# A change to a kernel

A Trainium2 kernel in raw Bass. Each change is traced through the code before it is run; then its result is given, and at the end why.

## The inputs

From the reference program:

~~~python
kernel_name = 'mk_flamingo_gated_d1_seqx_r2_091c78'
~~~

The reference program's inputs, by name, type and shape:

~~~text
x: float32 [16, 256, 512]
ctx_1024: float32 [16, 256, 512]
g_xattn: float32 [1]
g_ffn: float32 [1]
L0_xattn_Wq: float32 [512, 512]
L0_xattn_Wk: float32 [512, 512]
L0_xattn_Wv: float32 [512, 512]
L0_xattn_Wo: float32 [512, 512]
L0_xattn_bo: float32 [512]
L0_ffn_router_w: float32 [512, 8]
L0_ffn_w_gate: float32 [8, 512, 256]
L0_ffn_w_up: float32 [8, 512, 256]
L0_ffn_w_down: float32 [8, 256, 512]
L0_ffn_ws_gate: float32 [512, 512]
L0_ffn_ws_up: float32 [512, 512]
L0_ffn_ws_down: float32 [512, 512]
~~~

## The kernel

This version passes the check below. Parts that the changes do not touch are left out, as marked.

~~~python
from contextlib import ExitStack
from typing import Callable, NamedTuple
import concourse.bass as bass
from concourse import mybir
F32 = mybir.dt.float32
F32R = mybir.dt.float32r
F16 = mybir.dt.float16
BF16 = mybir.dt.bfloat16
I32 = mybir.dt.int32
ALU = mybir.AluOpType
ACT = mybir.ActivationFunctionType
AX = mybir.AxisListType
P = 128
B, S, D = 16, 256, 512
H = 16
DH = D // H
C = D // P
JH = P // DH
T = S // P
SCALE = float(DH) ** -0.5
EPS = 1e-5
E, F, TOP = 8, 256, 6
NE = E + 2
NEG = -3.0e38
BLK = 512
BT = BLK // P
FC = F // P
RSQRT_MAGIC = float(0x5F3759DF)
DMA = 16
HATS = 4
class At:
    def __init__(self, r, step, k):
        self.r, self.step, self.k = r, step, k
    def __add__(self, k):
        return At(self.r, self.step, self.k + k)
    def parity(self):
        return self.k % 2
    def over(self, n):
        return At(self.r, self.step // n, self.k // n)
    def times(self, c, plus=0):
        fixed = c * self.k + plus
        return fixed if isinstance(self.r, int) else self.r * (c * self.step) + fixed
def wait(eng, sem, value):
    if not isinstance(value, int) or value > 0:
        eng.wait_ge(sem, value)
def row(view, index):
    v = index.times(1)
    if isinstance(v, int):
        return view[v]
    names = ["o", "p", "t", "d"][: len(view.shape)]
    rest = " ".join(names[2:])
    return view[bass.ds(v, 1)].rearrange(f"o p {rest} -> (o p) {rest}")
def newton_rsqrt(pool, chain, passed, count, y, hv, a, made):
    STEPS = 3
# ... lines 55 to 83 left out
    xt_done: object
    c_lo_made: object
    max_made: object
    pt_lo_made: object
    pv_done: object
    early_free: object
class Engines(NamedTuple):
    sync: Callable
    gpsimd: Callable
    scalar: Callable
    vector: Callable
    tensor: Callable
def gated_block(nc, x, ctx_t, g_xattn, g_ffn, wq_t, wk_t, wv_t, wo_t, bo, router, w_gate, w_up, w_down, out):
    with ExitStack() as ctx:
        def sb(name, shape, dt=F32):
            return ctx.enter_context(nc.sbuf_tensor(name, shape, dt))
        ident = sb("ident", [P, P])
        gates, tanh_gates = sb("gates", [P, 2]), sb("tanh_gates", [P, 2])
        x1 = nc.dram_tensor("x1_between", [B * S, D], F32, kind="Internal").ap()
        x1t = nc.dram_tensor("x1_hat_t", [HATS, P, C, S], F32, kind="Internal").ap()
        done = Attended(*(ctx.enter_context(nc.semaphore(n)) for n in Attended._fields))
        with ExitStack() as memory:
            attention_block = attention(nc, ctx, memory, x, ctx_t, g_xattn, g_ffn, wq_t, wk_t, wv_t, wo_t, bo, x1, x1t, done,
                                        ident, gates, tanh_gates)
        start, second = experts(nc, ctx, x1, x1t, done, router, w_gate, w_up, w_down, out, ident, tanh_gates)
        first = attention_block(start)
        with nc.Block() as block:
            @block.sync
            def _(sp):
                first.sync(sp)
                second.sync(sp)
            @block.gpsimd
            def _(pool):
                first.gpsimd(pool)
                second.gpsimd(pool)
            @block.scalar
            def _(act):
                first.scalar(act)
                second.scalar(act)
            @block.vector
            def _(dve):
                first.vector(dve)
                second.vector(dve)
            @block.tensor
            def _(pe):
                first.tensor(pe)
                second.tensor(pe)
def attention(nc, ctx, memory, x, ctx_t, g_xattn, g_ffn, wq_t, wk_t, wv_t, wo_t, bo, x1, x1t, done, ident, gates, tanh_gates):
    def sb(name, shape, dt=F32):
        return memory.enter_context(nc.sbuf_tensor(name, shape, dt))
    def psum(name, shape):
        return memory.enter_context(nc.psum_tensor(name, shape, F32))
    def sem(name):
        return ctx.enter_context(nc.semaphore(name))
    WQ, WK, WV, WO = range(4)
    RAW_ORDER = (WK, WQ, WV, WO)
    HD = D // 2
    N_RAW = len(RAW_ORDER) * 2
    x_hat, x_hat_t = sb("x_hat", [P, T, D]), sb("x_hat_t", [P, C, S])
    x_in = sb("x_in", [P, T, D])
    c_in = sb("c_in", [P, C, S])
    w_parts = [[sb(f"w_{n}{mat}", [P, C, D], F32R) for n in ("hi", "lo")] for mat in (WQ, WK, WV)]
    c_hi, c_lo = sb("c_hi", [P, C, S], F32R), sb("c_lo", [P, C, S], F32R)
    q_hi, q_lo = sb("q_hi", [P, C, S], F32R), sb("q_lo", [P, C, S], F32R)
    k_hi, k_lo = sb("k_hi", [P, C, S], F32R), sb("k_lo", [P, C, S], F32R)
    def stacks(i):
        return sb(f"q_stack{i}", [P, H, S], F32R), sb(f"k_stack{i}", [P, H, S], F32R)
    even = stacks(0)
    v_parts = [sb("v_parts0", [P, T, 3, D], BF16)]
    v_rest = sb("v_rest", [P, D])
    w_parts.append([sb(f"w_{n}{WO}", [P, C, D], F32R) for n in ("hi", "lo")])
    v_parts.append(sb("v_parts1", [P, T, 3, D], BF16))
    t_hi, t_lo = sb("t_hi", [P, C, S], F32R), sb("t_lo", [P, C, S], F32R)
    with ExitStack() as weights_first:
        raw = [weights_first.enter_context(nc.sbuf_tensor(f"raw{n}", [P, C, HD], F32))[:] for n in range(N_RAW)]
    odd = stacks(1)
    q_stack, k_stack = zip(even, odd)
    def w_of(part, mat):
        return w_parts[mat][part][:]
    RING = 4
    probs = [sb(f"probs{i}", [P, 3 * P]) for i in range(RING)]
    pt_hi = [sb(f"pt_hi{i}", [P, 3 * P], F16) for i in range(2)]
    pt_lo = [sb(f"pt_lo{i}", [P, 3 * P], F16) for i in range(2)]
    Y_LATE = 2
    y = sb("y", [P, Y_LATE + 1, T, D // 2])
    y_sum = sb("y_sum", [P, T * JH, DH])
    mask = sb("mask", [P, 2 * P])
    bias = sb("bias", [P, D])
    x_res = sb("x_res", [P, T, D])
    neg_max = sb("neg_max", [P, H, T])
    row_sum = sb("row_sum", [P, H, T])
    row_inv = sb("row_inv", [P, JH, T])
    stats, mv = sb("stats", [P, T, 6]), sb("mv", [P, T, 2])
    var_eps, shifted = sb("var_eps", [P, T]), sb("shifted", [P, T], I32)
    half_var, rstd, newton = sb("half_var", [P, T]), sb("rstd", [P, T]), sb("newton", [P, T])
    stats2, mv2 = sb("stats2", [P, 6]), sb("mv2", [P, 2])
    var_eps2, shifted2 = sb("var_eps2", [P, 1]), sb("shifted2", [P, 1], I32)
    half_var2, rstd2, newton2 = sb("half_var2", [P, 1]), sb("rstd2", [P, 1]), sb("newton2", [P, 1])
    offset2 = sb("offset2", [P, 1])
    bank = [psum(f"bank{i}", [P, D]) for i in range(2)]
    sc_ps = [psum(f"scores{i}", [P, T, S]) for i in range(2)]
    pt_ps = [psum(f"probs_t{i}", [P, D]) for i in range(2)]
    y_ps = [psum(f"y{i}", [P, T, JH, 2, DH]) for i in range(2)]
    x1_stored, x1t_stored, x1_made, x_hat_made, hat_t_made, scores_done, o_done, v_done = done[:8]
    q_done, xt_done, c_lo_made, max_made, pt_lo_made, pv_done, early_free = done[8:]
    row_chain, guess2_made, pool_chain2 = sem("row_chain"), sem("guess2_made"), sem("pool_chain2")
    rstd2_made, offset2_made, hat_loaded = sem("rstd2_made"), sem("offset2_made"), sem("hat_loaded")
    raw_loaded = [sem(f"raw_loaded{i}") for i in range(2 * C)]
    small_loaded = sem("small_loaded")
    x_loaded, c_loaded, res_loaded = sem("x_loaded"), sem("c_loaded"), sem("res_loaded")
    stacked = [[sem(f"stacked{i}_{j}") for j in range(JH)] for i in range(2)]
    ident_made, mask_made, bias_made = sem("ident_made"), sem("mask_made"), sem("bias_made")
    pool_chain, rstd_made, v3_made = sem("pool_chain"), sem("rstd_made"), sem("v3_made")
    res_made = sem("res_made")
    pool_passed, dve_passed, sp_passed = sem("pool_passed"), sem("dve_passed"), sem("sp_passed")
    w_hi_made, tanh_made, c_hi_made = sem("w_hi_made"), sem("tanh_made"), sem("c_hi_made")
    xt_hi_made, q_hi_made, k_hi_made = sem("xt_hi_made"), sem("q_hi_made"), sem("k_hi_made")
    v1_made, v2_made, yt_hi_made = sem("v1_made"), sem("v2_made"), sem("yt_hi_made")
    probs_made, pt_hi_made = sem("probs_made"), sem("pt_hi_made")
    w_lo_made, guess_made, norm_chain = sem("w_lo_made"), sem("guess_made"), sem("norm_chain")
    xn_made, group_chain = sem("xn_made"), sem("group_chain")
    xt_lo_made, q_lo_made, k_lo_made = sem("xt_lo_made"), sem("q_lo_made"), sem("k_lo_made")
    v_rest_made, yt_lo_made = sem("v_rest_made"), sem("yt_lo_made")
    y_made = sem("y_made")
    k_done, yt_done, pt_done = sem("k_done"), sem("yt_done"), sem("pt_done")
    x_v = x.rearrange("(b t p) d -> b p t d", p=P, t=T)
    x1_v = x1.rearrange("(b t p) d -> b p t d", p=P, t=T)
    c_v = ctx_t.rearrange("(c p) (b t) -> b p c t", p=P, b=B)
    w_v = [w.rearrange("(c p) o -> p c o", p=P) for w in (wq_t, wk_t, wv_t, wo_t)]
    STACK_DMAS = 2 * 3
    PAIR = 2
    def iterations(eng, run):
        for i in range(-1, B + 1):
            run(At(0, 2, i))
    def has(i, ahead):
        return not isinstance(i.r, int) or 0 <= i.k + ahead < B
    def lagging(i, s, lag):
        back = s < lag
        if not has(i, -back):
            return None
        return i + (-1 if back else 0), (s - lag) % H
    TR_LAG, PV_LAG = 2, 4
    GROUP_LAG = PV_LAG + JH
    BANK_A, BANK_B = 0, 1
    K_SLOTS, K_EVAC = (0, 1, 2, 3), (2, 4)
    X_SLOTS, X_EVAC, X_BANKS = (0, 2), (1, 3), (BANK_B, BANK_A)
    Q_SLOTS, Q_EVAC = (4, 5, 6, 7), (6, 8)
    V_SLOTS, V_EVAC, V_SPLIT = ((8, 9), (10, 11)), (10, 12), (11, 13)
    Y_SLOTS, Y_EVAC, Y_BANKS = (8, 10), (9, 11), (BANK_B, BANK_A)
    O_SLOTS, O_EVAC = ((12, 13), (14, 15)), (14, 15)
    LN_SLOT, C_SLOT, XN_SLOT = 5, 12, 13
    RES_SLOT, MOMENTS_SLOT, STD_SLOT, HAT_SLOT = 6, 3, 4, 6
    HAT_FIRST, HAT_T_SLOT = 4, H - C
    def hat_tile(i):
        k = i.k - HAT_FIRST
        return k if 0 <= k < HATS * T else None
    def is_last(i):
        return isinstance(i.r, int) and i.k == B - 1
    def is_end(i):
        return isinstance(i.r, int) and i.k == B
    def phase(i):
        return i.k - (B - 2)
    def weights_at(i, s):
        return {0: (2, 3), 3: (4, 5), 7: (6, 7)}.get(s, ()) if isinstance(i.r, int) and i.k == -1 else ()
    def build(start):
        def sync(sp):
            sp.dma_start(c_in[:], c_v[0]).then_inc(c_loaded, DMA)
            sp.dma_start(x_in[:], x_v[0]).then_inc(x_loaded, DMA)
            for n in range(N_RAW):
                src = w_v[RAW_ORDER[n // 2]][:, :, (n % 2) * HD:(n % 2 + 1) * HD]
                sp.dma_start(raw[n], src).then_inc(raw_loaded[n], DMA)
                if n == 1:
                    sp.dma_start(gates[:, 0:1], g_xattn.partition_broadcast(P)).then_inc(small_loaded, DMA)
                    sp.dma_start(gates[:, 1:2], g_ffn.partition_broadcast(P)).then_inc(small_loaded, DMA)
                    sp.dma_start(bias[:], bo.partition_broadcast(P)).then_inc(small_loaded, DMA)
            sp.wait_ge(c_lo_made, 1)
            sp.dma_start(c_in[:], c_v[1]).then_inc(c_loaded, DMA)
            def stack(dst, j, group, src):
                lo, hi = group * DH, (group + 1) * DH
                return sp.dma_start(dst[lo:hi, j:H:JH, :].bitcast(F32), src[j * DH:(j + 1) * DH].bitcast(F32))
            def rows_again(k):
                b, t = k // T, k % T
                sp.wait_ge(x1_stored, DMA * (b + 1))
                wait(sp, hat_t_made, C * (k - 1))
                sp.dma_start(x_hat[:, t, :], x1_v[b][:, t, :]).then_inc(hat_loaded, DMA)
            def store_hat(b):
                sp.wait_ge(hat_t_made, C * T * (b + 1))
                sp.dma_start(x1t[b], x_hat_t[:]).then_inc(x1t_stored, DMA)
            def run(i):
                n, o, ln, far = i + 1, i + -1, i + 2, i + 3
                par = n.parity()
                k = hat_tile(i + -1)
                if k is not None and k % T == T - 1:
                    store_hat(k // T)
                if hat_tile(i) is not None:
                    rows_again(hat_tile(i))
                if has(i, -1):
                    wait(sp, x1_stored, o.times(DMA))
                    sp.dma_start(x_res[:], row(x_v, o)).then_inc(res_loaded, DMA)
                if is_last(i):
                    for j in range(JH):
                        sp.wait_ge(stacked[1][j], B // 2 * STACK_DMAS * DMA)
                    sp.wait_ge(v_done, T * B)
                    sp.wait_ge(scores_done, H * (B - 1))
                    sp.sem_inc(early_free, 1)
                if phase(i) in (0, 2):
                    start.sync(sp, phase(i), 0)
                if has(i, 2):
                    sp.wait_ge(xt_done, ln.times(T))
                    sp.dma_start(x_in[:], row(x_v, ln)).then_inc(x_loaded, DMA)
                if has(i, 1):
                    if isinstance(i.r, int) and i.k == 0:
                        sp.wait_ge(w_lo_made, N_RAW)
                    wait(sp, scores_done, n.times(H, -H))
                    sp.sem_inc(sp_passed, 1)
                    sp.wait_ge(k_lo_made, n.times(2, 2))
                    for j in range(JH):
                        stack(k_stack[par], j, 0, k_hi).then_inc(stacked[par][j], DMA)
                        stack(k_stack[par], j, 1, k_hi).then_inc(stacked[par][j], DMA)
                        stack(k_stack[par], j, 2, k_lo).then_inc(stacked[par][j], DMA)
                if phase(i) == 0:
                    start.sync(sp, phase(i), 1)
                if has(i, 1):
                    sp.wait_ge(q_lo_made, n.times(2, 2))
                    for j in range(JH):
                        stack(q_stack[par], j, 0, q_hi).then_inc(stacked[par][j], DMA)
                        stack(q_stack[par], j, 1, q_lo).then_inc(stacked[par][j], DMA)
                        stack(q_stack[par], j, 2, q_hi).then_inc(stacked[par][j], DMA)
                if phase(i) == 0:
                    start.sync(sp, phase(i), 2)
                if has(i, 3):
                    sp.wait_ge(c_lo_made, far.times(1))
                    sp.dma_start(c_in[:], row(c_v, far)).then_inc(c_loaded, DMA)
                if has(i, -1):
                    sp.wait_ge(x1_made, o.times(T, T))
                    sp.dma_start(row(x1_v, o), x_res[:]).then_inc(x1_stored, DMA)
            iterations(sp, run)
        def gpsimd(pool):
            pool.memset(ident[:], 0.0).then_inc(pool_chain, 1)
            pool.memset(mask[:], 0.0).then_inc(pool_chain, 1)
            pool.wait_ge(pool_chain, 2)
            pool.affine_select(out=ident[:], in_=ident[:], compare_op=ALU.not_equal, fill=1.0, base=0,
                               pattern=[[-1, P]], channel_multiplier=1).then_inc(ident_made, 1)
            pool.affine_select(out=mask[:, P:], in_=mask[:, P:], compare_op=ALU.is_ge, fill=NEG, base=0,
                               pattern=[[-1, P]], channel_multiplier=1).then_inc(mask_made, 1)
            NEWTON, ROW_NEWTON = 11, 12
            def inverse_std(ln):
                pool.wait_ge(guess_made, ln.times(1, 1))
                first = 2 + NEWTON * ln.k
                base = 0 if isinstance(ln.r, int) else ln.r * (NEWTON * ln.step)
                newton_rsqrt(pool, pool_chain, pool_passed, [first, base], rstd[:], half_var[:], newton[:], rstd_made)
            def row_inverse_std(k):
                pool.wait_ge(guess2_made, k + 1)
                newton_rsqrt(pool, pool_chain2, pool_passed, [ROW_NEWTON * k, 0], rstd2[:], half_var2[:], newton2[:], rstd2_made)
                pool.wait_ge(rstd2_made, k + 1)
                pool.tensor_tensor(offset2[:], mv2[:, 0:1], rstd2[:], ALU.mult).then_inc(pool_chain2, 1)
                pool.wait_ge(pool_chain2, ROW_NEWTON * (k + 1))
                pool.tensor_scalar(offset2[:], offset2[:], -1.0, None, ALU.mult).then_inc(offset2_made, 1)
            def context_lo(n):
                pool.wait_ge(c_hi_made, n.times(1, 1))
                pool.tensor_tensor(c_lo[:], c_in[:], c_hi[:].bitcast(F32), ALU.subtract).then_inc(c_lo_made, 1)
            def run(i):
                n, o, ln = i + 1, i + -1, i + 2
                for s in range(H):
                    if s in V_SPLIT and has(i, 1):
                        t, parts = V_SPLIT.index(s), v_parts[n.parity()]
                        pool.wait_ge(v2_made, n.times(T, t + 1))
                        pool.tensor_tensor(parts[:, t, 2, :], v_rest[:], parts[:, t, 1, :], ALU.subtract).then_inc(v3_made, 1)
                    if s == C_SLOT and has(i, 2):
                        context_lo(ln)
                    if s == RES_SLOT and has(i, -1):
                        pool.wait_ge(res_loaded, o.times(DMA, DMA))
                        for t in range(T):
                            pool.tensor_tensor(x_res[:, t, :], x_res[:, t, :], bias[:], ALU.add).then_inc(res_made, 1)
                    if s == LN_SLOT and has(i, 2):
                        inverse_std(ln)
                    if s == STD_SLOT and hat_tile(i) is not None:
                        row_inverse_std(hat_tile(i))
                    if phase(i) >= 0:
                        start.gpsimd(pool, phase(i), s)
            context_lo(At(0, 2, 0))
            inverse_std(At(0, 2, 0))
            pool.wait_ge(small_loaded, 3 * DMA)
            pool.wait_ge(tanh_made, 1)
            pool.tensor_scalar(bias[:], bias[:], tanh_gates[:, 0:1], None, ALU.mult).then_inc(bias_made, 1)
            pool.wait_ge(bias_made, 1)
            iterations(pool, run)
        def scalar(act):
            def context_hi(n):
                act.wait_ge(c_loaded, n.times(DMA, DMA))
                wait(act, v_done, n.times(T))
                act.copy(c_hi[:], c_in[:]).then_inc(c_hi_made, 1)
            context_hi(At(0, 2, 0))
            def weights_hi(n):
                act.wait_ge(raw_loaded[n], DMA)
                act.copy(w_of(0, RAW_ORDER[n // 2])[:, :, (n % 2) * HD:(n % 2 + 1) * HD], raw[n]).then_inc(w_hi_made, 1)
            weights_hi(0)
            weights_hi(1)
            act.wait_ge(small_loaded, 3 * DMA)
            act.activation(tanh_gates[:], gates[:], ACT.Tanh).then_inc(tanh_made, 1)
            def rows_hi(t, b, made):
                act.copy(t_hi[:, :, t * P:(t + 1) * P], bank[b][:].rearrange("p (c t) -> p c t", c=C)).then_inc(made, 1)
            def normalise_rows(k):
                act.wait_ge(offset2_made, k + 1)
                act.activation(x_hat[:, k % T, :], x_hat[:, k % T, :], ACT.Identity, bias=offset2[:],
                               scale=rstd2[:]).then_inc(x_hat_made, 1)
            def keep_hat(k, c, src):
                wait(act, x1t_stored, DMA * (k // T))
                act.copy(x_hat_t[:, c, k % T * P:(k % T + 1) * P], src).then_inc(hat_t_made, 1)
            def run(i):
                n, o, ln = i + 1, i + -1, i + 2
                for s in range(H):
                    if has(i, 1):
# ... lines 397 to 402 left out
                        if s in V_SPLIT:
                            t, parts = V_SPLIT.index(s), v_parts[n.parity()]
                            act.wait_ge(v_rest_made, n.times(T, t + 1))
                            act.copy(parts[:, t, 1, :], v_rest[:]).then_inc(v2_made, 1)
                        if s in X_EVAC:
# ... lines 408 to 438 left out
                    if has(i, 0):
# ... lines 440 to 443 left out
                        act.activation(p[:, P:], p[:, P:], ACT.Exp, bias=neg_max[:, s, 1:2],
                                       scale=-1.0, accum_out=row_sum[:, s, 1:2]).then_inc(probs_made, 1)
                    if s == C_SLOT and has(i, 2):
                        context_hi(ln)
                    for m in weights_at(i, s):
# ... lines 449 to 454 left out
        def vector(dve):
            NORM_STEPS = 2 * T + 2
            PER_GROUP = 2
# ... lines 458 to 475 left out
            def normalise(ln):
                dve.wait_ge(rstd_made, ln.times(1, 1))
                for t in range(T):
                    dve.tensor_scalar(x_in[:, t, :], x_in[:, t, :], mv[:, t, 0:1], rstd[:, t:t + 1],
                                      ALU.subtract, ALU.mult).then_inc(xn_made, 1)
            statistics(At(0, 2, 0))
            def weights_lo(n):
                dve.wait_ge(w_hi_made, n + 1)
                hi, lo = (w_of(k, RAW_ORDER[n // 2])[:, :, (n % 2) * HD:(n % 2 + 1) * HD] for k in range(2))
                dve.tensor_tensor(lo, raw[n], hi.bitcast(F32), ALU.subtract).then_inc(w_lo_made, 1)
            weights_lo(0)
            weights_lo(1)
            normalise(At(0, 2, 0))
            dve.wait_ge(mask_made, 1)
            def rows_lo(t, b, made):
                part = slice(t * P, (t + 1) * P)
                dve.tensor_tensor(t_lo[:, :, part], bank[b][:].rearrange("p (c t) -> p c t", c=C),
                                  t_hi[:, :, part].bitcast(F32), ALU.subtract).then_inc(made, 1)
            def close_group(b, g):
                steps = PER_GROUP * (H // JH)
                first, heads = PER_GROUP * g, slice(JH * g, JH * (g + 1))
                dve.wait_ge(pv_done, b.times(H, JH * (g + 1)))
                if g in (0, 2):
                    wait(dve, yt_done, b.times(T, -T if g == 0 else 0))
                dve.reciprocal(row_inv[:], row_sum[:, heads, :]).then_inc(group_chain, 1)
                dve.tensor_reduce(y_sum[:], y_ps[g % 2][:].rearrange("p t h x d -> p (t h) d x"), AX.X,
                                  ALU.add).then_inc(group_chain, 1)
                dve.wait_ge(group_chain, b.times(steps, first + PER_GROUP))
                part, at = (b.parity(), g * P) if g < 2 else (Y_LATE, (g - 2) * P)
                dve.tensor_tensor(y[:, part, :, at:at + P].rearrange("p t (h d) -> p t h d", d=DH),
                                  y_sum[:].rearrange("p (t h) d -> p t h d", t=T),
                                  row_inv[:].rearrange("p h t -> p t h").unsqueeze(3).to_broadcast([P, T, JH, DH]),
                                  ALU.mult).then_inc(y_made, 1)
            def residual(o, t):
                dve.wait_ge(o_done, o.times(T, t + 1))
                dve.wait_ge(res_made, o.times(T, t + 1))
                dve.scalar_tensor_tensor(out=x_res[:, t, :], in0=bank[t][:], scalar=tanh_gates[:, 0:1],
                                         in1=x_res[:, t, :], op0=ALU.mult, op1=ALU.add).then_inc(x1_made, 1)
            ROW_STEPS = 4
            def row_moments(k):
                dve.wait_ge(hat_loaded, DMA * (k + 1))
                dve.bn_stats(stats2[:], x_hat[:, k % T, :]).then_inc(row_chain, 1)
                dve.wait_ge(row_chain, ROW_STEPS * k + 1)
                wait(dve, x_hat_made, k)
                dve.bn_aggr(mv2[:], stats2[:]).then_inc(row_chain, 1)
                dve.wait_ge(row_chain, ROW_STEPS * k + 2)
                dve.tensor_scalar(var_eps2[:], mv2[:, 1:2], EPS, None, ALU.add).then_inc(row_chain, 1)
                dve.wait_ge(row_chain, ROW_STEPS * k + 3)
                dve.tensor_scalar(shifted2[:], var_eps2[:].bitcast(I32), 1, None,
                                  ALU.logical_shift_right).then_inc(row_chain, 1)
                dve.tensor_scalar(half_var2[:], var_eps2[:], -0.5, None, ALU.mult)
                dve.wait_ge(row_chain, ROW_STEPS * k + 4)
                dve.tensor_scalar(rstd2[:].bitcast(I32), shifted2[:], -1.0, RSQRT_MAGIC, ALU.mult,
                                  ALU.add).then_inc(guess2_made, 1)
            def run(i):
                n, o, ln = i + 1, i + -1, i + 2
                for s in range(H):
                    if has(i, 0):
                        dve.wait_ge(scores_done, i.times(H, s + 1))
                        wait(dve, pt_done, i.times(H, s - RING + 1))
                        dve.sem_inc(dve_passed, 1)
                        p = probs[s % RING]
                        for t in range(T):
                            keys = slice(0, P * (t + 1))
                            dst = p[:, 0:P] if t == 0 else p[:, P:]
                            ins = dve.tensor_tensor_reduce(dst, sc_ps[s % 2][:, t, keys], mask[:, P * (1 - t):], -SCALE, -NEG,
                                                           ALU.add, ALU.min, neg_max[:, s, t:t + 1])
                        ins.then_inc(max_made, 1)
                    if has(i, 1):
                        if s in V_EVAC:
                            t = V_EVAC.index(s)
                            dve.wait_ge(v1_made, n.times(T, t + 1))
                            wait(dve, v3_made, n.times(T, t))
                            dve.tensor_tensor(v_rest[:], bank[t][:], v_parts[n.parity()][:, t, 0, :],
                                              ALU.subtract).then_inc(v_rest_made, 1)
                        if s in X_EVAC:
                            t = X_EVAC.index(s)
                            dve.wait_ge(xt_hi_made, n.times(T, t + 1))
                            rows_lo(t, X_BANKS[t], xt_lo_made)
                        for slots, hi, lo, hi_made, made in ((Q_EVAC, q_hi, q_lo, q_hi_made, q_lo_made),
                                                             (K_EVAC, k_hi, k_lo, k_hi_made, k_lo_made)):
                            if s in slots:
                                u = slots.index(s)
                                part = slice(PAIR * u, PAIR * (u + 1))
                                dve.wait_ge(hi_made, n.times(2, u + 1))
                                dve.tensor_tensor(lo[:, part, :], bank[u][:].rearrange("p (m t) -> p m t", m=PAIR),
                                                  hi[:, part, :].bitcast(F32), ALU.subtract).then_inc(made, 1)
                    if has(i, -1):
                        if s in Y_EVAC:
                            t = Y_EVAC.index(s)
                            dve.wait_ge(yt_hi_made, o.times(T, t + 1))
                            rows_lo(t, Y_BANKS[t], yt_lo_made)
                        if s == O_EVAC[0]:
                            residual(o, 0)
                    if (bh := lagging(i, s, TR_LAG)):
                        b, h = bh
                        dve.wait_ge(pt_hi_made, b.times(H, h + 1))
                        dve.tensor_tensor(pt_lo[h % 2][:], pt_ps[h % 2][:, 0:3 * P], pt_hi[h % 2][:],
                                          ALU.subtract).then_inc(pt_lo_made, 1)
                    if (bh := lagging(i, s, GROUP_LAG)) and bh[1] % JH == 0:
                        close_group(bh[0], bh[1] // JH)
                    for m in weights_at(i, s):
                        weights_lo(m)
                    if s == MOMENTS_SLOT and hat_tile(i) is not None:
                        row_moments(hat_tile(i))
                    if phase(i) >= 0:
                        start.vector(dve, phase(i), s)
                    if s == LN_SLOT and has(i, 2):
                        statistics(ln)
                    if s == XN_SLOT and has(i, 2):
                        normalise(ln)
                    if s == O_EVAC[1] and has(i, -1):
                        residual(o, 1)
            iterations(dve, run)
        def tensor(pe):
            pe.wait_ge(ident_made, 1)
            PASSES = ((0, 0), (1, 0), (0, 1))
            HALF_CHUNKS = (range(0, C // 2), range(C // 2, C))
            def transpose_rows(chunk, dst):
                for c in range(C):
                    ins = pe.transpose(dst[:, c * P:(c + 1) * P], chunk(c), ident[:])
                return ins
            def y_chunk(b, t, c):
                return y[:, b.parity() if c < 2 else Y_LATE, t, c % 2 * P:(c % 2 + 1) * P]
            def three_pass(dst, stationary, moving, chunks=range(C)):
                for c in chunks:
                    for k, (a, b) in enumerate(PASSES):
                        ins = pe.matmul(dst, stationary[a](c), moving[b](c), start=(c == 0 and k == 0),
                                        stop=(c == C - 1 and k == len(PASSES) - 1))
                return ins
            def weight(mat, lo=0, hi=D):
                return lambda c: w_of(0, mat)[:, c, lo:hi], lambda c: w_of(1, mat)[:, c, lo:hi]
            def rows(hi, lo, part=slice(0, S)):
                return lambda c: hi[:, c, part], lambda c: lo[:, c, part]
            def tile(t):
                return slice(t * P, (t + 1) * P)
            def split(mat, first, halves=2):
                wait(pe, w_lo_made, 2 * RAW_ORDER.index(mat) + halves if first else 0)
            def project(m, mat, src, done):
                ins = three_pass(bank[m // PAIR][:, (m % PAIR) * S:(m % PAIR + 1) * S],
                                 weight(mat, m * P, (m + 1) * P), src)
                if m % PAIR == PAIR - 1:
                    ins.then_inc(done, 1)
            def units(i, s):
                n, o = i + 1, i + -1
                first = isinstance(n.r, int) and n.k == 0
                if has(i, 1):
                    if s in K_SLOTS:
                        m = K_SLOTS.index(s)
                        if m == 0:
                            pe.wait_ge(c_lo_made, n.times(1, 1))
                            split(WK, first, 1)
                            wait(pe, x1_made, n.times(T, 1 - 3 * T))
                        elif m == PAIR:
                            split(WK, first)
                            pe.wait_ge(xt_lo_made, n.times(T, 1))
                        project(m, WK, rows(c_hi, c_lo), k_done)
                    if s in X_SLOTS:
                        t = X_SLOTS.index(s)
                        pe.wait_ge(xn_made, n.times(T, t + 1))
                        if t == 0:
                            wait(pe, x1_made, n.times(T, 2 - 3 * T))
                        else:
                            pe.wait_ge(k_lo_made, n.times(2, 1))
                        transpose_rows(lambda c: x_in[:, t, c * P:(c + 1) * P], bank[X_BANKS[t]]).then_inc(xt_done, 1)
                    if s in Q_SLOTS:
                        m = Q_SLOTS.index(s)
                        if m == 0:
                            split(WQ, first, 1)
                            pe.wait_ge(xt_lo_made, n.times(T, T))
                        elif m == PAIR:
                            split(WQ, first)
                            pe.wait_ge(k_lo_made, n.times(2, 2))
                        project(m, WQ, rows(t_hi, t_lo), q_done)
                    for t in range(T):
                        if s in V_SLOTS[t]:
                            half = V_SLOTS[t].index(s)
                            if half == 0 and t == 0:
                                split(WV, first)
                                pe.wait_ge(q_lo_made, n.times(2, 1))
                            elif half == 0 and has(i, -1):
                                pe.wait_ge(yt_lo_made, o.times(T, 1))
                            elif half == 0:
                                pe.wait_ge(q_lo_made, n.times(2, 2))
                            ins = three_pass(bank[t][:], rows(c_hi, c_lo, tile(t)), weight(WV), HALF_CHUNKS[half])
                            if half == 1:
                                ins.then_inc(v_done, 1)
                if has(i, -1):
                    if s in Y_SLOTS:
                        t = Y_SLOTS.index(s)
                        if t == 0:
                            pe.wait_ge(y_made, o.times(H // JH, H // JH))
                        if has(i, 1) and t == 0:
                            pe.wait_ge(q_lo_made, n.times(2, 2))
                        elif has(i, 1):
                            pe.wait_ge(v_rest_made, n.times(T, 1))
                        else:
                            wait(pe, x1_made, o.times(T, (0, 1 - T)[t]))
                        transpose_rows(lambda c: y_chunk(o, t, c), bank[Y_BANKS[t]]).then_inc(yt_done, 1)
                    for t in range(T):
                        if s in O_SLOTS[t]:
                            half = O_SLOTS[t].index(s)
                            if half == 0 and t == 0:
                                split(WO, isinstance(o.r, int) and o.k == 0)
                                pe.wait_ge(yt_lo_made, o.times(T, T))
                            elif half == 0 and has(i, 1):
                                pe.wait_ge(v_rest_made, n.times(T, T))
                            ins = three_pass(bank[t][:], rows(t_hi, t_lo, tile(t)), weight(WO), HALF_CHUNKS[half])
                            if half == 1:
                                ins.then_inc(o_done, 1)
            def run(i):
                for s in range(H):
                    if has(i, 0):
                        par = i.parity()
                        if s < JH:
                            pe.wait_ge(stacked[par][s], i.over(2).times(STACK_DMAS * DMA, STACK_DMAS * DMA))
                        wait(pe, max_made, i.times(H, s - 1))
                        pairs = slice(0, 3 * DH)
                        for t in range(T):
                            ins = pe.matmul(sc_ps[s % 2][:, t, :], q_stack[par][pairs, s, tile(t)],
                                            k_stack[par][pairs, s, :], start=True, stop=True)
                        ins.then_inc(scores_done, 1)
                    if (bh := lagging(i, s, PV_LAG)):
                        b, h = bh
                        g, hg, v = h // JH, h % JH, v_parts[b.parity()]
                        if h == 0:
                            pe.wait_ge(v3_made, b.times(T, T))
                        if hg == 0:
                            wait(pe, y_made, b.times(H // JH, g - 1))
                        pe.wait_ge(pt_lo_made, b.times(H, h + 1))
                        col = slice(h * DH, (h + 1) * DH)
                        for t, blocks in ((0, ((0, 0),)), (1, ((1, 0), (2, 1)))):
                            for k, (blk, key) in enumerate(blocks):
                                last = k == len(blocks) - 1
                                dst = y_ps[g % 2][:, t, hg]
                                pe.matmul(dst, pt_hi[h % 2][:, tile(blk)], v[:, key, 0:2, col], start=(k == 0), stop=False)
                                pe.matmul(dst[:, 1], pt_hi[h % 2][:, tile(blk)], v[:, key, 2, col], start=False, stop=False)
                                ins = pe.matmul(dst, pt_lo[h % 2][:, tile(blk)], v[:, key, 0:2, col], start=False, stop=last)
                        ins.then_inc(pv_done, 1)
                    if (bh := lagging(i, s, TR_LAG)):
                        b, h = bh
                        pe.wait_ge(probs_made, b.times(H, h + 1))
                        wait(pe, pt_lo_made, b.times(H, h - 1))
                        if hat_tile(i) is not None and s >= HAT_T_SLOT:
                            k, c = hat_tile(i), s - HAT_T_SLOT
                            pe.wait_ge(x_hat_made, k + 1)
                            pe.transpose(pt_ps[h % 2][:, 3 * P:], x_hat[:, k % T, c * P:(c + 1) * P], ident[:])
                        for k in range(3):
                            ins = pe.transpose(pt_ps[h % 2][:, tile(k)], probs[h % RING][:, tile(k)], ident[:])
                        ins.then_inc(pt_done, 1)
                    units(i, s)
                    if phase(i) == 2:
                        start.tensor(pe, s)
            iterations(pe, run)
        return Engines(sync, gpsimd, scalar, vector, tensor)
    return build
def experts(nc, ctx, x1, x1t, done, router, w_gate, w_up, w_down, out, ident, tanh_gates):
    def sb(name, shape, dt=F32):
        return ctx.enter_context(nc.sbuf_tensor(name, shape, dt))
    def sem(name):
        return ctx.enter_context(nc.semaphore(name))
    QUARTERS, GROUPS = 4, 2
    BLOCKS = QUARTERS * GROUPS
    TILES = GROUPS * BT
    STAGES = QUARTERS * NE
    GATE, UP, DOWN = range(3)
    CH, FH = C // 2, F // 2
    A11, A12, S1, S2, S3, S4, A22 = range(7)
    B11, B21, T1, B22, T2, T3, T4 = range(7)
    PARTS = 7
    ALPHA, BETA, GAMMA, DELTA = range(4)
    PRODUCTS = ((A11, B11, ALPHA), (S2, T2, BETA), (A12, B21, ALPHA), (S1, T1, GAMMA),
                (S3, T3, DELTA), (S4, B22, GAMMA), (A22, T4, DELTA))
    P1, P6, P2, P5, P7, P3, P4 = range(1, 8)
    LAST_USE = {B11: P1, T2: P6, B21: P2, T1: P5, T3: P7, B22: P3, T4: P4}
    C11, C21, C12, C22 = range(4)
    U2, V, SUM22, SUM12, SUM21 = range(1, 6)
    SUMS = 5
    HIDDEN = (C11, C21, C22, C12)
    GATED = (C22, C12, C21)
    x1_stored, x1t_stored, x1_made, x_hat_made, hat_t_made, scores_done, o_done, v_done = done[:8]
    q_done, xt_done, c_lo_made, max_made, pt_lo_made, pv_done, early_free = done[8:]
    x_t = sb("x_t", [P, GROUPS, C, BLK])
    t_sum = [sb(f"t_sum{i}", [P, CH, BLK]) for i in range(3)]
    w_sums = sb("w_sums", [P, 4, CH, FH])
    g_raw, u_raw = sb("g_raw", [P, C, F]), sb("u_raw", [P, C, F])
    ops_hi, ops_lo = (sb(f"ops_{n}", [P, 2, PARTS, CH, FH], F32R) for n in ("hi", "lo"))
    xo_hi, xo_lo = sb("xo_hi", [P, PARTS, CH, BLK], F32R), sb("xo_lo", [P, PARTS, CH, BLK], F32R)
    with ExitStack() as tables:
        def small(name, shape, dt=F32):
            return tables.enter_context(nc.sbuf_tensor(name, shape, dt))
        r_w, r_parts = small("router_w", [P, C, E]), small("r_parts", [P, C, 2, E], F32R)
        before = small("before", [P, E, E])
        stats, mv = small("norm_stats", [P, 2, BT, 6]), small("norm_mv", [P, 2, BT, 2])
        var_eps, shifted = small("norm_var_eps", [P, 2, BT]), small("norm_shifted", [P, 2, BT], I32)
        half_var, rstd, newton = small("norm_half_var", [P, 2, BT]), small("norm_rstd", [P, 2, BT]), small("norm_newton", [P, 2, BT])
        offset = small("norm_offset", [P, 2, BT])
        top, total, inverse = small("top", [P, TILES]), small("total", [P, TILES]), small("inverse", [P, TILES])
        shift, weights, share = small("shift", [P, TILES, E]), small("weights", [P, TILES, E]), small("share", [P, TILES, E])
        rank, logit = small("rank", [P, TILES, E]), small("logit", [P, TILES, E])
        scale = small("scale", [P, QUARTERS, TILES, NE])
    sb("tables_space", [P, FC * D])
    acc = [sb(f"acc{i}", [P, BT, D]) for i in range(GROUPS)]
    h_hi, h_lo = sb("h_hi", [P, 4, BLK], F32R), sb("h_lo", [P, 4, BLK], F32R)
# ... lines 780 to 788 left out
    RING = 4
    dn_ps = [ctx.enter_context(nc.psum_tensor(f"down{i}", [P, D], F32)) for i in range(2)]
    gu_ps = [ctx.enter_context(nc.psum_tensor(f"gate_up{i}", [P, BLK], F32)) for i in range(4)]
    dn_ps += [ctx.enter_context(nc.psum_tensor(f"down{i}", [P, D], F32)) for i in range(2, RING)]
# ... lines 793 to 817 left out
    ROWS_AT = (6, 8)
    LOAD_AT, STATS_AT, NORM_AT = (3, 6), (4, 6), (5, 7)
    def opens(m):
        return m % NE == 0
    def closes(m):
        return m % NE == NE - 1
    def following(m):
        q = m // NE + 1
        return q if q < QUARTERS else None
# ... lines 827 to 844 left out
    USE = ring_uses()
    def ring(*use):
        return dn_ps[USE[use] % RING]
    def after(*use):
        return USE[use] + 1
    def free(*use):
        return USE[use] + 1 - RING
    def x_lo_by(eng, q, b):
        eng.wait_ge(xo_hi_made, PARTS * q + XO.index(b) + 1)
        eng.tensor_tensor(xo_lo[:, b], X_SOURCE[b], xo_hi[:, b].bitcast(F32),
                          ALU.subtract).then_inc(xo_lo_pooled if b in ON_POOL[q] else xo_lo_made, 1)
    def wait_x_lo(eng, q, b):
        pooled = b in ON_POOL[q]
        order = [(k, x) for k in range(QUARTERS) for x in XO if (x in ON_POOL[k]) == pooled]
        eng.wait_ge(xo_lo_pooled if pooled else xo_lo_made, order.index((q, b)) + 1)
    def x_half(b):
        return x_t[:, b // 2, CH * (b % 2):CH * (b % 2 + 1), :]
    X11, X21, X12, X22 = range(4)
    X_SOURCE = {B11: x_half(X11), B21: x_half(X21), T1: t_sum[0][:], B22: x_half(X22), T2: t_sum[1][:], T3: x_half(X12), T4: t_sum[2][:]}
    XO = (B11, T2, B21, T1, T3, B22, T4)
    ON_POOL = ((B11, T2, B21, T1),) + 3 * ((T1, T4),)
    X_SUMS = (T1, T2, T3, T4)
    W_PARTS = (slice(A11, A12 + 1), slice(S1, S2 + 1), slice(S3, S4 + 1), slice(A22, A22 + 1))
    W_A, W_C1, W_C2, W_B = range(4)
    def w_source(which, part):
        raw = raws[which]
        if part == W_A:
            return raw[:, :, 0:FH].rearrange("p (a c) f -> p a c f", a=2)
        if part == W_B:
            return raw[:, CH:, FH:].unsqueeze(1)
        return w_sums[:, 2 * (part - W_C1):2 * (part - W_C1) + 2]
    def load_raw(sp, which, e):
        sp.dma_start(raws[which][:], (g_v, u_v, d_v)[which][e]).then_inc(raw_loaded[which], DMA)
    def load_rows(sp, k):
        sp.dma_start(x_rows[:], x1_v[k]).then_inc(x1_loaded[k], DMA)
    def load_acc(sp, q, t):
        sp.dma_start(acc[t // BT][:, t % BT, :], x1_v[GROUPS * q + t // BT][:, t % BT, :]).then_inc(acc_loaded[t], DMA)
# ... lines 882 to 893 left out
    def weights_lo(dve, j, part):
        which, part_of = j % 2, W_PARTS[part]
        dve.wait_ge(ops_hi_made, 3 * j + (1, 2, 2, 3)[part])
        dve.tensor_tensor(ops_lo[:, which, part_of], w_source(which, part), ops_hi[:, which, part_of].bitcast(F32),
                          ALU.subtract).then_inc(ops_lo_made, 1)
# ... lines 899 to 910 left out
    def down_hi(act, m):
        act.wait_ge(raw_loaded[DOWN], DMA * (m + 1))
        if m >= 2:
            act.wait_ge(ring_done, after("down", m - 2, TILES - 1))
        act.copy(d_hi[m % 2][:], d_raw[:]).then_inc(d_hi_made, 1)
    def down_lo(dve, m):
        dve.wait_ge(d_hi_made, m + 1)
        dve.tensor_tensor(d_lo[m % 2][:], d_raw[:], d_hi[m % 2][:].bitcast(F32), ALU.subtract).then_inc(d_lo_made, 1)
    NORM_STEPS, NEWTON = 2 * BT + 2, 12
# ... lines 920 to 937 left out
    def inverse_std(pool, k):
        s, n = k % 2, k - GROUPS
        pool.wait_ge(e_guess_made, n + 1)
        newton_rsqrt(pool, e_pool_chain, e_pool_passed, [NEWTON * n, 0], rstd[:, s], half_var[:, s], newton[:, s], e_rstd_made)
        pool.wait_ge(e_rstd_made, n + 1)
        pool.tensor_tensor(offset[:, s], mv[:, s, :, 0], rstd[:, s], ALU.mult).then_inc(e_pool_chain, 1)
        pool.wait_ge(e_pool_chain, NEWTON * (n + 1))
        pool.tensor_scalar(offset[:, s], offset[:, s], -1.0, None, ALU.mult).then_inc(e_offset_made, 1)
    def normalise(act, k):
        s = k % 2
        act.wait_ge(e_offset_made, k - GROUPS + 1)
        for t in range(BT):
            act.activation(x_rows[:, t, :], x_rows[:, t, :], ACT.Identity, bias=offset[:, s, t:t + 1],
                           scale=rstd[:, s, t:t + 1]).then_inc(e_xn_made, 1)
    ROUTE_STEPS = 11
    def x_sums_ready(pool, q):
        if q:
            pool.wait_ge(ring_read, after("rows", q, TILES - 1))
            for b in XO:
                wait_x_lo(pool, q - 1, b)
            pool.wait_ge(route_chain, ROUTE_STEPS * q)
        else:
            for block in range(GROUPS):
                pool.wait_ge(x_t_loaded[block], 2 * DMA)
            pool.wait_ge(q_done, 2 * B)
# ... lines 963 to 976 left out
    def x_hi(act, q, b):
        if b in X_SUMS:
            act.wait_ge(x_sum_made, len(X_SUMS) * q + X_SUMS.index(b) + 1)
        elif q:
            act.wait_ge(ring_read, after("rows", q, (TILES if b == B22 else BT) - 1))
        if q:
            act.wait_ge(product_done, PARTS * (2 * NE * q - 1) + LAST_USE[b])
        act.copy(xo_hi[:, b], X_SOURCE[b]).then_inc(xo_hi_made, 1)
    def copy_first(act, j):
        act.wait_ge(product_done, PARTS * j + P1)
        act.copy(first[:], gu_ps[ALPHA][:]).then_inc(first_made, 1)
    def silu_first(act, m):
        act.wait_ge(product_done, PARTS * 2 * m + P2)
        act.activation(gated[:, C11, :], gu_ps[ALPHA][:], ACT.Silu).then_inc(silu_made, 1)
    def target(j, blk):
        return (hidden if j % 2 == UP else gated)[:, blk, :]
    def second_sum(dve, j):
        dve.wait_ge(product_done, PARTS * j + P6)
        dve.wait_ge(first_made, j + 1)
        dve.tensor_tensor(second[:], gu_ps[BETA][:], first[:], ALU.add).then_inc(sum_made, 1)
    def third_sum(dve, j):
        dve.wait_ge(product_done, PARTS * j + P5)
        dve.wait_ge(sum_made, SUMS * j + U2)
        dve.tensor_tensor(target(j, C22), gu_ps[GAMMA][:], second[:], ALU.add).then_inc(sum_made, 1)
    def sum_22(dve, j):
        dve.wait_ge(product_done, PARTS * j + P7)
        dve.wait_ge(sum_made, SUMS * j + V)
        dve.tensor_tensor(target(j, C22), gu_ps[DELTA][:], target(j, C22), ALU.add).then_inc(sum_made, 1)
    def sum_12(dve, j):
        dve.wait_ge(product_done, PARTS * j + P3)
        dve.tensor_tensor(target(j, C12), gu_ps[GAMMA][:], second[:], ALU.add).then_inc(sum_made, 1)
    def sum_21(dve, j):
        dve.wait_ge(product_done, PARTS * j + P4)
        dve.tensor_tensor(target(j, C21), gu_ps[DELTA][:], second[:], ALU.add).then_inc(sum_made, 1)
    PASSES = ((0, 0), (1, 0), (0, 1))
    ops, xo, h = (ops_hi, ops_lo), (xo_hi, xo_lo), (h_hi, h_lo)
    def product(pe, j, k):
        a, b, bank = PRODUCTS[k]
        which = j % 2
        begins = bank not in [p[2] for p in PRODUCTS[:k]]
        for c in range(CH):
            for i, (x, y) in enumerate(PASSES):
                ins = pe.matmul(gu_ps[bank][:], ops[x][:, which, a, c, :], xo[y][:, b, c, :],
                                start=(begins and c == 0 and i == 0), stop=(c == CH - 1 and i == len(PASSES) - 1), skip_group_check=True)
        ins.then_inc(product_done, 1)
# ... lines 1022 to 1024 left out
        def operand(b):
            if opening:
                wait_x_lo(pe, q, b)
# ... lines 1028 to 1166 left out
    def start_tensor(pe, s):
        some = {4: (0, 1), 5: (2, 3), 6: (4,), 9: (5,), 11: (6,)}.get(s)
        if some:
            products(pe, 0, GATE, some)
    def sync(sp):
        LATE = 4
        def store(q, t):
            sp.wait_ge(ring_read, after("down", NE * q + NE - 1, t))
            sp.dma_start(out_v[GROUPS * q + t // BT][:, t % BT, :],
                         acc[t // BT][:, t % BT, :]).then_inc(stored[t], DMA)
# ... lines 1177 to 1210 left out
        def gate_hidden(m, blk):
            pool.wait_ge(sum_made, SUMS * (2 * m + 1) + (SUM22, SUM12, SUM21)[GATED.index(blk)])
            pool.wait_ge(silu_made, 4 * m + 2 + GATED.index(blk))
            pool.tensor_tensor(hidden[:, blk, :], hidden[:, blk, :], gated[:, blk, :], ALU.mult).then_inc(gated_made, 1)
# ... lines 1215 to 1233 left out
        def silu(m, blk):
            act.wait_ge(sum_made, SUMS * 2 * m + (SUM22, SUM12, SUM21)[GATED.index(blk)])
            act.activation(gated[:, blk, :], gated[:, blk, :], ACT.Silu).then_inc(silu_made, 1)
        def hidden_hi(m, blk):
            if blk == C11:
                act.wait_ge(h11_made, m + 1)
            else:
                act.wait_ge(gated_made, 3 * m + GATED.index(blk) + 1)
            if m and blk in (C11, C21):
                act.wait_ge(ring_done, after("down", m - 1, BT - 1))
            elif m:
                act.wait_ge(ring_done, after("down", m - 1, TILES - 1))
            act.copy(h_hi[:, blk, :], hidden[:, blk, :]).then_inc(h_hi_made, 1)
        def exponentials(q):
            act.wait_ge(shift_made, q + 1)
            act.activation(weights[:], shift[:], ACT.Exp).then_inc(exp_made, 1)
# ... lines 1250 to 1295 left out
        def rows(q, t):
            dve.wait_ge(ring_done, after("rows", q, t))
            part = slice(t % BT * P, (t % BT + 1) * P)
            dve.tensor_copy(x_t[:, t // BT, :, part],
                            ring("rows", q, t)[:].rearrange("p (c t) -> p c t", c=C)).then_inc(ring_read, 1)
        def x_lo(q, b):
            x_lo_by(dve, q, b)
        def copy_logits(q, g):
            dve.wait_ge(ring_done, after("logits", q, g))
            dve.tensor_copy(logits_t[:, g * BLK:(g + 1) * BLK], ring("logits", q, g)[0:2 * E, :]).then_inc(ring_read, 1)
        def link(q, step, ins):
            ins.then_inc(route_chain, 1)
            dve.wait_ge(route_chain, ROUTE_STEPS * q + step)
        wide = [P, TILES, E]
        def largest(q):
            dve.wait_ge(ring_done, after("back", q, 0))
            both = ring("back", q, 0)[:, 0:TILES * 2 * E].rearrange("p (t x e) -> p t e x", t=TILES, x=2)
            dve.tensor_reduce(logit[:], both, AX.X, ALU.add).then_inc(ring_read, 1)
            dve.wait_ge(ring_read, after("back", q, 0))
            link(q, 1, dve.tensor_reduce(top[:], logit[:], AX.X, ALU.max))
            dve.tensor_tensor(shift[:], logit[:], top[:].unsqueeze(2).to_broadcast(wide), ALU.subtract).then_inc(shift_made, 1)
        def shares(q):
            dve.wait_ge(exp_made, q + 1)
            link(q, 2, dve.tensor_reduce(total[:], weights[:], AX.X, ALU.add))
            link(q, 3, dve.reciprocal(inverse[:], total[:]))
            link(q, 4, dve.tensor_tensor(share[:], weights[:], inverse[:].unsqueeze(2).to_broadcast(wide), ALU.mult))
# ... lines 1322 to 1331 left out
        def hidden_first(m):
            dve.wait_ge(product_done, PARTS * (2 * m + 1) + P2)
            dve.wait_ge(silu_made, 4 * m + 1)
            dve.tensor_tensor(hidden[:, C11, :], gu_ps[ALPHA][:], gated[:, C11, :], ALU.mult).then_inc(h11_made, 1)
        def hidden_lo(m, blk):
            dve.wait_ge(h_hi_made, 4 * m + HIDDEN.index(blk) + 1)
            dve.tensor_tensor(h_lo[:, blk, :], hidden[:, blk, :], h_hi[:, blk, :].bitcast(F32),
                              ALU.subtract).then_inc(h_lo_made, 1)
        def add(m, t):
            q, e = m // NE, m % NE
            part = acc[t // BT][:, t % BT, :]
            if e == 0:
                dve.wait_ge(acc_loaded[t], DMA * (q + 1))
            else:
                dve.wait_ge(ring_read, after("down", m - 1, t))
            dve.wait_ge(ring_done, after("down", m, t))
            dve.scalar_tensor_tensor(out=part, in0=ring("down", m, t)[:], scalar=scale[:, q, t, e:e + 1], in1=part,
                                     op0=ALU.mult, op1=ALU.add).then_inc(ring_read, 1)
# ... lines 1350 to 1446 left out
        def rows(q, t):
            dst = ring("rows", q, t)
            pe.wait_ge(e_xn_made, TILES * (q - 1) + t + 1)
            wait(pe, ring_read, free("rows", q, t))
            for c in range(C):
                ins = pe.transpose(dst[:, c * P:(c + 1) * P],
                                   x_rows[:, t % BT, c * P:(c + 1) * P], ident[:])
            ins.then_inc(ring_done, 1)
# ... lines 1455 to 1469 left out
        def back(q):
            dst = ring("back", q, 0)
            pe.wait_ge(ring_read, max(after("logits", q, GROUPS - 1), free("back", q, 0)))
            for t in range(TILES):
                ins = pe.transpose(dst[:, t * 2 * E:(t + 1) * 2 * E], logits_t[:, t * P:(t + 1) * P], ident[0:2 * E, 0:2 * E])
            ins.then_inc(ring_done, 1)
# ... lines 1476 to 1516 left out
def kernel(**inputs):
# ... lines 1518 to 1522 left out
    def with_shared(experts_w, shared, axis):
        parts = np.split(shared, 2, axis=axis)
        return np.concatenate([experts_w, np.stack(parts)])
# ... lines 1526 to 1541 left out
    aps = {k: nc.dram_tensor(f"in_{k}", v.shape, mybir.dt.from_np(v.dtype), kind="ExternalInput").ap() for k, v in arrays.items()}
    out = nc.dram_tensor("out_0", (B * S, D), F32, kind="ExternalOutput").ap()
# ... lines 1544 to 1547 left out
~~~

## The check

Each version is built for the chip and then run in the instruction-level simulator with its race detector on. The run must end, and the outputs must be finite and agree with the reference within bounds. A version can fail by a data race, a semaphore race, a deadlock, NaN or inf, wrong values, a read of memory that it has not written, or a refusal by the build. The simulator fills memory that was never written with NaN and refuses most reads of bytes that still belong to an earlier tile. The race detector takes semaphore waits and drains, with what follows from them, as order. Queue order serves between TensorE's matmuls and transposes, except in the row-tile case below; on another engine it does not order a compute instruction's write after an earlier compute instruction's read, whatever the distance. It also counts as data races, when nothing orders them, two engines on one PSUM bank and 32-partition quadrant, reads included; two matmuls from different row tiles of one tiling mode into one bank and quadrant; and two Pool instructions in which different Q7 cores both read or both write the same 16 partitions, the cores being counted from each operand's start partition. A wait on an engine's compute instruction covers its earlier compute instructions. Most reads of SBUF or PSUM bytes last written under another tensor's name are refused, padding included.

## Change 1, to the kernel above

~~~diff
--- before.py
+++ after.py
@@ -231,7 +231,7 @@
     V_SLOTS, V_EVAC, V_SPLIT = ((8, 9), (10, 11)), (10, 12), (11, 13)
     Y_SLOTS, Y_EVAC, Y_BANKS = (8, 10), (9, 11), (BANK_B, BANK_A)
     O_SLOTS, O_EVAC = ((12, 13), (14, 15)), (14, 15)
-    LN_SLOT, C_SLOT, XN_SLOT = 5, 12, 13
+    LN_SLOT, C_SLOT, XN_SLOT = 5, 12, 10
     RES_SLOT, MOMENTS_SLOT, STD_SLOT, HAT_SLOT = 6, 3, 4, 6
     HAT_FIRST, HAT_T_SLOT = 4, H - C
     def hat_tile(i):
~~~

### Trace

1. The single hunk changes `XN_SLOT` from 13 to 10. `LN_SLOT` and `C_SLOT` keep their values. On the vector engine, `normalise(ln)` now issues in slot 10 rather than slot 13. It touches `x_in`, `mv`, `rstd`, and the semaphores `rstd_made` (waited on) and `xn_made` (two increments). No shape, size or operand changes.

2. Can the earlier `rstd_made` wait hang? `normalise` has `dve.wait_ge(rstd_made, ln.times(1, 1))`. At i=-1, ln=1, so it needs 2. The pool runs `inverse_std(ln)` in slot 5 after `guess_made` from `statistics(ln)`, which the vector engine issues in its own slot 5. Between slots 5 and 10 the pool needs nothing that the vector engine issues after slot 10. The load of `x_in` for ln=1 waits for `xt_done` >= 2, which TensorE reaches in slot 2. At i=13, the last trip with `has(i, 2)`, the order is the same and `phase(13)` is -1. No cycle forms.

3. Is the in-place write of `x_in` safe against its readers? The transposes of batch n finish before the reload, through `sp.wait_ge(xt_done, ln.times(T))`. The reload reaches the vector engine through `statistics`, whose body is partly left out; its position at slot 5 is unchanged. The data side gives the same values.

4. The consumer is TensorE in the next iteration, slot 0: `pe.wait_ge(xn_made, n.times(T, t + 1))`, followed by a transpose into `bank[X_BANKS[0]]`, which is `bank[1]`. This wait also covers every vector instruction issued before `normalise`. With slot 13 that included the slot 12 work; with slot 10 it does not. The slot 12 work of interest is `V_EVAC` t=1: `dve.tensor_tensor(v_rest[:], bank[t][:], ...)` reads `bank[1]`. Is that read ordered before the transpose some other way?

5. Middle trip, i=5, n=6: slot 0 has `wait(pe, x1_made, n.times(T, 2 - 3 * T))`, value 8. This is `residual(3, 1)` from slot 15 of i=4, later than that iteration's slot 12. The wait `wait(pe, max_made, i.times(H, s - 1))` also asks for 79, the vector engine's s=14 work of i=4. Covered twice. At i=1, n=2, `x1_made` asks for 0 and is skipped, but `max_made` asks for 15, which the vector engine issues in slot 14 of i=0. That is covered too. At i=14, n=15, the same two waits hold.

6. First trip, i=0, n=1. In i=-1 there was no `has(i, 0)`, so no `max_made` exists; the wait asks for -1 and is skipped. `x1_made` asks for 2*1-4 = -2 and is skipped. Both lagging blocks return None. What remains is `stacked[0][0]` >= 96, `c_lo_made` >= 2 and `xn_made` >= 3.

7. `stacked[0][0]`: the DMAs issue after `k_lo_made` >= 2 and `q_lo_made` >= 2, vector slots 4 and 8 of i=-1. Neither reaches slot 12.

8. `c_lo_made` >= 2: the pool's `context_lo(1)` runs in slot 12. Before it, in slot 11, the pool waited for `v2_made` >= 1, which follows `v_rest_made` >= 1. That covers the slot 10 read of `bank[0]`, so K's matmul into `bank[0]` is safe. The second part, `v2_made` >= 2, is waited on only in pool slot 13, after `context_lo`. Its input `c_hi_made` >= 2 comes from ScalarE `context_hi(1)`, which waits for `c_loaded` and `v_done` >= 2; ScalarE's `v_rest_made` >= 2 wait stands in slot 13, later. ScalarE's hi evacuation is left out, but it feeds `v1_made`, on which the slot 12 read itself depends, so it cannot follow that read.

9. `xn_made` >= 3 is now incremented in slot 10 of i=-1, ahead of the slot 12 read. The vector engine still has to wait for `v1_made` >= 2 and `v3_made` >= 1 before it reads `bank[1]`. TensorE's own last waits in i=-1 are `q_lo_made` >= 2 for V t=1; slots 12 to 15 hold none, since there is no O projection.

10. The transpose of `x_in` tile 0 in i=0 therefore writes `bank[1]` with nothing ordering it after the vector read that makes `v_rest` for batch 0, tile 1. The Trainium skill's page "PSUM — Partial Sum Buffer" calls for a semaphore guard per bank and quadrant between a TensorE write and a VectorE read. Likely timing favours the read, since `c_lo_made` takes two long copies, but that is no order.

11. Weighing: there is no hang and no illegal operand, and values would probably survive. The missing order at i=0, slot 0 holds on every schedule, because it is a missing edge. The forecast is a data race on `bank[1]` between `v_rest`'s read and the first X transpose of batch 1.

Verdict before the run: it fails with a data race (chance of passing: 5 in 100).

### Result

The version failed with a data race.

~~~text
PsumBankConflict: PSUM bank conflict (core 0): PE WRITE(bank1) and the earlier DVE READ(bank1) both use PSUM bank 1, partitions 0-31, and nothing orders them: the earlier instruction is DVE instruction #36 and engine PE is only synchronized with DVE instructions through #34.
Prior Instruction I-7135 : DVE TensorTensor wait:S[v3_made]>=1 out=[dt.float32@v_rest_set:[[512, 128], [1, 512]]] in=[dt.float32@bank1_set:[[512, 128], [1, 512]], dt.bfloat16@v_parts0_set+1536:[[3072, 128], [1, 512]]] op=AluOpType.subtract  update:S[v_rest_made]++1
Current Instruction I-13695 :  PE Matmult wait:S[xn_made]>=3 out=[dt.float32@bank1_set:[[512, 128], [1, 128]]] in=[dt.float32@ident_set:[[128, 128], [1, 128]], dt.float32@x_in_set:[[1024, 128], [1, 128]]] start_tensor_calc=True stop_tensor_calc=True is_transpose=True tile_size=(128, 128) tile_position=(0, 0) 
~~~

## Trying a fix

Step 10 names this fault. I-7135, DVE #36, is the `v_rest` read of `bank1` for batch 0, tile 1; I-13695 is the first transpose of batch 1. Its `xn_made` >= 3 is reached at DVE #34, so TensorE must also wait for `v_rest_made` >= 2.

~~~diff
--- before.py
+++ after.py
@@ -636,4 +636,5 @@
                         if t == 0:
                             wait(pe, x1_made, n.times(T, 2 - 3 * T))
+                            wait(pe, v_rest_made, n.times(T))
                         else:
                             pe.wait_ge(k_lo_made, n.times(2, 1))
~~~

The new wait asks for 2 at n=1, exactly the slot 12 increment after the bank 1 read, and is skipped at n=0. That read needs TensorE only through slot 11 of the trip before, so no cycle forms. The next increment follows batch n's `v_done`, hence follows this wait, so the semaphore is safe. `bank[0]` stays covered through `c_lo_made`. The remaining risk is another edge that `xn_made` carried into a left-out line. Chance of passing: 93 in 100.

The patched version passed the check.

The run confirms that the missing edge was the only fault the check found; nothing was run on a chip. The patch cures it: only the trip with n = 1 gains an order, and later ones already had it through `max_made`. It keeps that transpose from overlapping the read, as the kernel before the change did, while `normalise` keeps slot 10. The forecast's link from batch n's `v_done` to the next increment rests on left-out ScalarE lines.

## Why change 1 failed

The deciding rule comes from the skill page "PSUM — Partial Sum Buffer": two engines on one bank and quadrant need an order between them. With `XN_SLOT` 13, `normalise` followed the slot 12 read in the vector queue, and a wait on its increments covered that read as well.

The missing order is real on a chip: if the accesses overlap, the page gives a hardware error and wrong reads. Whether timing makes them overlap is not run.

The trace in hindsight. Step 9 decided it, with step 6 removing the `max_made` and `x1_made` covers for the first trip and steps 7 and 8 closing the indirect paths. The failing run bears out step 8's judgement that no path through ScalarE or the pool orders the t=1 read before the transpose, although part of that ScalarE code is left out. Step 3 leaned on `statistics` and calls its body partly left out; in fact the whole body is left out and only its calls are printed. The patched version passed with `normalise` still in slot 10. The values of the failing version, which step 11 expected to survive, are not settled; those of the patched version passed.

To carry over. When a producer moves earlier on its queue, list the instructions it used to follow and now precedes, and check that each is still ordered before the next conflicting access on another engine. On one PSUM bank and quadrant any access by another engine conflicts; on SBUF bytes it conflicts where either of the two writes. Check above all first trips where waits for counts of zero or less are skipped.
